# A change to a kernel

A Trainium2 kernel in raw Bass. Each change is traced through the code before it is run; then its result is given, and at the end why.

## The inputs

From the reference program:

~~~python
kernel_name = 'mk_perceiver_d1_seqx_r2_e246e9'
~~~

The reference program's inputs, by name, type and shape:

~~~text
x: float32 [8, 64, 512]
ctx_1024: float32 [8, 1601, 512]
L0_xattn_Wq: float32 [512, 512]
L0_xattn_bq: float32 [512]
L0_xattn_Wk: float32 [512, 512]
L0_xattn_bk: float32 [512]
L0_xattn_Wv: float32 [512, 512]
L0_xattn_bv: float32 [512]
L0_xattn_Wo: float32 [512, 512]
L0_xattn_bo: float32 [512]
L0_attn_Wk: float32 [512, 64]
L0_attn_Wv: float32 [512, 64]
L0_attn_Wq: float32 [8, 512, 64]
L0_attn_Wp: float32 [512, 512]
L0_attn_bp: float32 [512]
L0_ffn_rW: float32 [512, 8]
L0_ffn_rb: float32 [8]
L0_ffn_W1: float32 [8, 512, 2048]
L0_ffn_b1: float32 [8, 2048]
L0_ffn_W2: float32 [8, 2048, 512]
L0_ffn_b2: float32 [8, 512]
L0_ffn_sW1: float32 [2, 512, 2048]
L0_ffn_sb1: float32 [2, 2048]
L0_ffn_sW2: float32 [2, 2048, 512]
L0_ffn_sb2: float32 [2, 512]
~~~

## The kernel

This version passes the check below. Parts that the changes do not touch are left out, as marked.

~~~python
from contextlib import ExitStack
import concourse.bass as bass
from concourse import mybir
F32 = mybir.dt.float32
F32R = mybir.dt.float32r
BF16 = mybir.dt.bfloat16
U32 = mybir.dt.uint32
I32 = mybir.dt.int32
ALU = mybir.AluOpType
ACT = mybir.ActivationFunctionType
AX = mybir.AxisListType
P = 128
D = 512
# ... lines 14 to 28 stand in the diff
TR = 4
NR = 8
NBLK = 15
NSH = 16
NDIR = 7
NSLOT = NCH + 2 * NSH + 1
ROUTE = NCH + 15
PLACE = ROUTE + 2
# ... lines 37 to 57 stand in the diff
            early += [(i, 0)] * (slot == f) + [(i, 2)] * (slot == f + 1) + [(i, 3)] * (slot == f + 2)
            late += [(i, 1)] * (slot == f)
    return early, late
def ending(slot, lag):
    b, r = divmod(slot - (PER - 1) - lag, PER)
    return b if r == 0 and 0 <= b < NB else None
def finished(slot):
    den, nrm = [], []
    for b in range(NB):
        lag = slot - PER * b - (PER - 1)
        last = b == NB - 1
# ... lines 69 to 75 left out
def normalised_by(b):
    return 10 * min(b + 1, NB - 2) + (0, 6, 9)[max(b - (NB - 3), 0)]
def halved(slot, what):
    return next((t for t in range(3) if slot == (slot_of(t, 0) - 5, slot_of(t, 5))[what]), None)
def slot_of(t, d):
# ... lines 81 to 84 left out
    return 2 * PER * t + 2 * PER + 6 + (9 if d == 10 else d)
def tile(slot, d):
    return next((t for t in range(4) if slot_of(t, d) == slot), None)
def norm(l, t):
    return t if l == 0 else 4 + 2 * t + l - 1
def values_in(slot):
    if slot + 2 < NCH - 3:
        return slot + 2
    return slot if NCH - 3 <= slot < NCH else None
def group(slot):
    if not 0 <= slot < NCH or slot % PER % 2:
        return ()
    return (slot, slot + 1) if slot % PER < PER - 1 else (slot,)
def group_of(n):
    return group(n) or group(n - 1)
def group_before(slot):
    if slot == NCH:
        return group(NCH - 1)
    if not group(slot) or slot == 0:
        return ()
    return group(slot - 2) or group(slot - 1)
def projections():
    uses = [("k", 0, g) for g in range(4)] + [("v", 0), ("v", 1)]
    for n in range(NSLOT):
        early, late = key_groups(n)
        for d, what in STEPS:
            if tile(n, d) is not None:
                uses.append((what, tile(n, d)))
        if tile(n, 9) is not None:
            uses += [("o", tile(n, 9), b) for b in range(2)]
        uses += [("d", b) for b in finished(n)[0]]
        uses += [("k", i, g) for i, g in early + late]
# ... lines 117 to 125 stand in the diff
            return st.enter_context(nc.sbuf_tensor(name, shape, dt))
        bank = [st.enter_context(nc.psum_tensor(f"bank{i}", [P, 512], F32)) for i in range(2)]
        sc = st.enter_context(nc.psum_tensor("sc", [P, 4, 512], F32))
        bank += [sc[:, i, :] for i in range(4)]
        bank += [st.enter_context(nc.psum_tensor(f"bank{i}", [P, 512], F32)) for i in range(6, 8)]
        ident = sb("ident", [P, P])
# ... lines 132 to 134 left out
        xres = sb("xres", [P, 4, D])
        xn = sb("xn", [P, 4, D])
        with ExitStack() as over:
            xT = over.enter_context(nc.sbuf_tensor("xT", [P, 4, D], F32))
        sb("xT01", [P, 2, D])
# ... lines 140 to 145 left out
        bqs = sb("bqs", [P, 4])
        bkt = sb("bkt", [P, 4])
        bvt = sb("bvt", [P, 4, 64])
        bot = sb("bot", [P, D])
        bpt = sb("bpt", [P, D])
# ... lines 151 to 204 left out
        def sb1(name, shape, dt=F32):
            return part1.enter_context(nc.sbuf_tensor(name, shape, dt))
        wkh = sb1("wkh", [P, 4, D], F32R)
        wkl = sb1("wkl", [P, 4, D], F32R)
        wvh = sb1("wvh", [P, 4, D], F32R)
        wvl = sb1("wvl", [P, 4, D], F32R)
        cxh = sb1("cxh", [P, 2, 4, WID], F32R)
        cxl = sb1("cxl", [P, 2, 4, WID], F32R)
        ctxt = sb1("ctxt", [P, 4 * WID])
# ... lines 214 to 227 stand in the diff
        dacc = xn[:, :, :].rearrange("p (a c) n -> p a (c n)", a=2)
# ... lines 229 to 251 stand in the diff
        hTl = hl[:, :, :].rearrange("p a (b k) -> p (a b) k", b=4)
        yh = xAh[:, 0:2, :].rearrange("p b k -> p (b k)")
        yl = xAl[:, 0:2, :].rearrange("p b k -> p (b k)")
        xg = xT[:, 2:4, :].rearrange("p a (t k) -> p a t k", t=4)
        iotaw = xT[:, 0, :].bitcast(I32)
        yr = xT[:, 0:2, :]
        second = (sm, xa, bot, bpt)
        xrows = nc.dram_tensor("xrows", (4 * P, D), F32, kind="Internal").ap()
        table = nc.dram_tensor("table", (NBLK * P, 3), F32, kind="Internal").ap()
        yrows = nc.dram_tensor("yrows", (2 * 4 * P + NBLK * P, D), F32, kind="Internal").ap()
        names = (
            "wk_in wk2_in wv_in wq_in wo_in aq_in ap_in x_in bk_in small_in ctx_in rows_in zero_in table_in tab_in even_in odd_in even_out odd_out yz_in y_in out_in "
            "k_pe v_pe s_pe p_pe d_pe wo_pe xt_pe q_pe xa_pe q2_pe kv_pe s2_pe pt_pe o_pe pr_pe t3_pe gate_pe pos_pe wt_pe tg_pe "
# ... lines 265 to 271 stand in the diff
        ).split()
        s = {n: st.enter_context(nc.semaphore(n)) for n in names}
        ring_in = [st.enter_context(nc.semaphore(f"ring{i}_in")) for i in range(NR)]
        b1_in = [st.enter_context(nc.semaphore(f"b1_{k}_in")) for k in range(NBLK)]
        pj = [bank[0], bank[1]]
        uses = projections()
        use = {u: n for n, u in enumerate(uses)}
        pob = bank[6:8]
        three = ((0, 0), (0, 1), (1, 0))
        def up_bank(s_):
            return bank[2 + s_ % 2] if s_ else bank[6]
        def unit_shared(s_, kind):
            return 2 * (s_ // 2) + kind
        def unit_routed(k, q, kind):
            return 32 + 8 * k + 4 * kind + q
        def unit_split(m):
            return m if m < 32 else unit_routed(*divmod(m - 32, 4), 1)
        def slot(n):
# ... lines 290 to 295 stand in the diff
        def score_read(n, kn, hb):
            c0 = 256 * (n - group_of(n)[0])
            return sc[0:kn, 2 * hb:2 * hb + 2, c0:c0 + 256]
        def weights_view(n, kn, hb):
            return tt[0:kn, n % TR, 512 * hb:512 * hb + 512].rearrange("p (h c) -> p h c", h=2)
        def ctx_views(i):
            n, u = width(i), i % 2
            return (ctxt[:, 0:4 * n].rearrange("p (c k) -> p c k", c=4), cxh[:, u, :, 0:n], cxl[:, u, :, 0:n])
        def wait_rows(e, l, t):
            if t < 3:
                e.wait_ge(s["xa_pool"], 2 * t + l)
            else:
# ... lines 308 to 315 stand in the diff
            e.dma_start(bkt[:], bk).then_inc(s["bk_in"], 16)
            e.dma_start(xres[:], x).then_inc(s["x_in"], 16)
            e.dma_start(wvt[:], wv).then_inc(s["wv_in"], 16)
            e.dma_start(wqt[:], wq).then_inc(s["wq_in"], 16)
            for dst, src in ((bqt[:], bq), (bvt[:], bv), (bot[:], bo), (bpt[:], abp), (rbt[:], rb), (rwt[:], rw),
                             (b1s[:, 0, :], b1[8]), (b1s[:, 1, :], b1[9]), (akt[:], ak), (avt[:], av)):
                e.dma_start(dst, src).then_inc(s["small_in"], 16)
# ... lines 323 to 327 left out
            def load_shared(n):
                e_, r = divmod(n % 16, 8)
                q, kind = divmod(r, 2)
                e.dma_start(ring[slot(n)][:], (w1, w2)[kind][8 + e_, q]).then_inc(ring_in[slot(n)], 16)
            e.wait_ge(s["cl_dve"], 1)
            load_ctx(1)
            e.wait_ge(s["cl_pool"], 1)
            load_ctx(2)
            e.wait_ge(s["q_pe"], 4)
            e.dma_start(wot[:], wo).then_inc(s["wo_in"], 16)
            for n in range(NCH):
                for i in range(3, NPART):
                    if first(i - 2) - 2 == n:
                        e.wait_ge(s["cl_pool"], i - 1)
                        load_ctx(i)
                if n == 3:
                    e.wait_ge(s["zero_dve"], 2)
                    e.dma_start(table.rearrange("(p k) c -> p (k c)", p=P),
                                blank[:, :, :].rearrange("p k c -> p (k c)")).then_inc(s["zero_in"], 16)
                    e.wait_ge(s["k2_pool"], 1)
                    e.dma_start(yrows[0:8 * P, :].rearrange("(p a) (b c) -> p (a b) c", p=P, b=2),
                                K2[:, :, :].rearrange("p a k -> p (a k)").unsqueeze(1).to_broadcast([P, 16, 256])
# ... lines 350 to 355 stand in the diff
                    e.dma_start(wqt[:], aq).then_inc(s["aq_in"], 16)
                t = tile(n, 3)
                if t is not None:
                    e.wait_ge(s["q2_pe"], t + 1)
                    e.dma_start(wqt[:], ap_).then_inc(s["ap_in"], 16)
                t = tile(n, 11)
# ... lines 362 to 369 stand in the diff
                m = n - NR
                if m < 32:
                    e.wait_ge(s["wl_dve"], m + 1)
                else:
                    k, r = divmod(m - 32, 8)
                    kind, q = divmod(r, 4)
# ... lines 376 to 380 left out
            load_shared(2)
            e.wait_ge(s["v_pe"], NCH)
            for n in range(3, 5):
                load_shared(n)
            e.wait_ge(s["p_pe"], NCH)
            e.wait_ge(s["da_pool"], NCH)
            for n in range(5, 8):
                load_shared(n)
            for n in range(8, 32):
                if n == 23:
                    store_rows(3)
                if n == 11:
                    e.wait_ge(s["wo_pe"], 4)
                    e.dma_start(wqt[:], aq).then_inc(s["aq_in"], 16)
                if n == 16:
                    e.wait_ge(s["q2_pe"], 4)
                    e.dma_start(wqt[:], ap_).then_inc(s["ap_in"], 16)
                wait_slot(n)
                load_shared(n)
            e.wait_ge(s["rt_dve"], RT_INT)
            blocks = e.value_load(kint[0:1, 15:16], min_val=0, max_val=NBLK)
            def load_block(k):
                ex = e.value_load(kint[0:1, k:k + 1], min_val=0, max_val=7)
                e.dma_start(b1r[:, k, :], b1[ex]).then_inc(b1_in[k], 16)
                for kind in (0, 1):
                    for q in range(4):
                        n = unit_routed(k, q, kind)
                        wait_slot(n)
                        e.dma_start(ring[slot(n)][:], (w1, w2)[kind][ex, q]).then_inc(ring_in[slot(n)], 16)
# ... lines 410 to 426 left out
        def pool(e):
# ... lines 428 to 456 left out
            def context_lo(i):
                src, hi, lo = ctx_views(i)
                e.wait_ge(s["ch_act"], i + 1)
                e.tensor_tensor(lo, src, hi.bitcast(F32), ALU.subtract).then_inc(s["cl_pool"], 1)
            def sums(n):
                kn, w, y = chunk(n)[2], n % TR, (n // PER) % 2
                e.wait_ge(s["f_dve"], 2 * n + 2)
                if n:
                    e.wait_ge(s["da_pool"], n)
                if n % PER == 0:
                    if n >= 2 * PER:
                        e.wait_ge(s["d_pe"], n // PER - 1)
                    else:
                        e.wait_ge(s["q_pe"], 4)
                    e.tensor_copy(dacc[0:kn, y, :], tt[0:kn, w, :]).then_inc(s["da_pool"], 1)
# ... lines 472 to 477 left out
            def rows(l, t):
                e.wait_ge(s["rstd_act"], 2 * norm(l, t) + 2)
                if l == 1 and t:
                    e.wait_ge(s["rows_in"], 16 * t)
                e.tensor_scalar(xa[:], xres[:, t, :], mv[:, t, 0:1], rstd[:, t:t + 1], ALU.subtract,
                                ALU.mult).then_inc(s["xa_pool"], 1)
# ... lines 484 to 491 left out
            def output_weights_lo(t, what):
                e.wait_ge(s["woh_act"], 2 * t + what + 1)
                e.tensor_tensor(wol[:], wqt[:], woh[:].bitcast(F32), ALU.subtract).then_inc(s["wol_pool"], 1)
# ... lines 495 to 517 left out
            e.iota(iotaw, pattern=[[1, D]], base=0, channel_multiplier=0).then_inc(s["wide_pool"], 1)
# ... lines 519 to 554 left out
        def pe(e):
# ... lines 556 to 558 left out
            def take(*what):
                u = use[what]
                if u >= 2:
                    e.wait_ge(s["proj_read"], u - 1)
                return pj[u % 2]
            def first_keys():
                n = width(0)
                for h in range(2):
                    for x_, (a, b) in enumerate(((0, 0), (1, 0), (0, 1))):
# ... lines 568 to 572 left out
                        elif x_ == 1:
                            e.wait_ge(s["wkl_dve"], h + 1)
                        elif h == 0:
                            e.wait_ge(s["cl_dve"], 1)
                        for g in range(4):
                            for c in (2 * h, 2 * h + 1):
                                m = e.matmul(key_bank(0, g)[:, 0:n], (wkh, wkl)[a][:, c, g * P:(g + 1) * P],
                                             (cxh, cxl)[b][:, 0, c, 0:n], start=(x_ == 0 and c == 0),
# ... lines 581 to 583 left out
            def keys(i, g):
                u, n = i % 2, width(i)
                n += n % 2
                dst = take("k", i, g)
                if g == 0:
                    e.wait_ge(s["ch_act"], i + 1)
                    e.wait_ge(s["cl_pool"], i)
                for c in range(4):
                    for x_, (a, b) in enumerate(three):
                        m = e.matmul(dst[:, 0:n], (wkh, wkl)[a][:, c, g * P:(g + 1) * P], (cxh, cxl)[b][:, u, c, 0:n],
                                     start=(c == 0 and x_ == 0), stop=(c == 3 and x_ == 2))
                m.then_inc(s["k_pe"], 1)
            def values(n):
                i, k, kn = chunk(n)
                u = i % 2
                dst = take("v", n)
                if n == 0:
                    e.wait_ge(s["wvl_dve"], 1)
                for c in range(4):
                    for x_, (a, b) in enumerate(three):
                        m = e.matmul(dst[0:kn, :], (cxh, cxl)[a][:, u, c, k * P:k * P + kn], (wvh, wvl)[b][:, c, :],
                                     start=(c == 0 and x_ == 0), stop=(c == 3 and x_ == 2))
# ... lines 606 to 612 stand in the diff
                    e.wait_ge(s["q_act"], 4)
                for g in range(4):
                    if k == 0:
                        e.wait_ge(s["proj_read"], use["k", i, g] + 1)
                    for h in range(4):
                        r = slice(32 * h, 32 * h + 32)
                        m = e.matmul(sc[0:kn, h, c0 + 64 * g:c0 + 64 * g + 64], kk[r, u, g, k * P:k * P + kn],
                                     qc[r, g, 64 * b:64 * b + 64], start=True, stop=True)
                m.then_inc(s["s_pe"], 1)
            def weighted(n):
                kn, b = chunk(n)[2], n // PER
                head, tail = n % PER == 0, n % PER == PER - 1
                e.wait_ge(s["proj_read"], use["v", n] + 1)
                e.wait_ge(s["f_dve"], 2 * n + 2)
                if head and b >= 2:
                    e.wait_ge(s["cr_dve"], normalised_by(b - 2))
                for g in range(4):
                    for h in range(4):
                        m = e.matmul(pob[b % 2][32 * h:32 * h + 32, 64 * g:64 * g + 64],
                                     va[0:kn, n % VR, P * g + 32 * h:P * g + 32 * h + 32],
                                     tt[0:kn, n % TR, 256 * h + 64 * g:256 * h + 64 * g + 64],
                                     start=(head and g == 0), stop=(tail and g == 3), skip_group_check=True)
                m.then_inc(s["p_pe"], 1)
            def denominators(b):
                dst = take("d", b)
                e.wait_ge(s["da_pool"], PER * b + PER)
                if b == 0:
                    e.wait_ge(s["unit_pool"], 1)
                for h in range(4):
                    m = e.matmul(dst[32 * h:32 * h + 32, 0:256], unit[:], dacc[:, b % 2, 256 * h:256 * h + 256],
                                 start=True, stop=True)
                m.then_inc(s["d_pe"], 1)
            def output(t):
                dst = take("w", t)
# ... lines 647 to 658 left out
            def turn(t, dst):
                e.wait_ge(s["xn_dve"], t + 1)
                for c in range(4):
                    m = e.transpose(dst[:, c * P:(c + 1) * P], xn[:, t, c * P:(c + 1) * P], ident[:])
                m.then_inc(s["xt_pe"], 1)
            def gate(t):
                dst = take("g", t)
                e.wait_ge(s["proj_read"], use["t3", t] + 1)
# ... lines 667 to 669 left out
            def turn_third(t):
                dst = take("t3", t)
# ... lines 672 to 675 left out
            def turn_rows(t):
                dst = take("turn", t)
# ... lines 678 to 681 left out
            def self_queries(t):
                dst = take("q", t)
                e.wait_ge(s["proj_read"], use["turn", t] + 1)
# ... lines 685 to 690 left out
            def self_keys(t):
                dst = take("kv", t)
# ... lines 693 to 699 left out
            def self_scores(t):
                dst = take("sc", t)[:].rearrange("p (r m b s) -> p r m b s", r=2, m=2, b=2)
                e.wait_ge(s["proj_read"], use["kv", t] + 1)
                for b in range(2):
                    for mp in range(2):
                        c0 = 256 * b + 128 * mp
# ... lines 706 to 708 left out
            def turn_attention(t):
                dst = take("pt", t)
# ... lines 711 to 714 left out
                for hp in range(4):
                    m = e.transpose(dst[:, P * hp:P * hp + P], sm[:, P * hp:P * hp + P], ident[:])
                m.then_inc(s["pt_pe"], 1)
            def attended(t, b):
                dst = take("o", t, b)
                r = slice(64 * b, 64 * b + 64)
                e.wait_ge(s["proj_read"], use["pt", t] + 1)
                pv = pT.rearrange("p (h x t) -> p x h t", h=4, x=2)
                for x_ in range(2):
                    m = e.matmul(dst[64 * x_:64 * x_ + 64, 0:256], V2[r, 0:64], pv[r, x_, :, :], start=True, stop=True)
                m.then_inc(s["o_pe"], 1)
            def self_output(t):
                dst = take("pr", t)
                e.wait_ge(s["proj_read"], use["o", t, 1] + 1)
                if t == 3:
                    e.wait_ge(s["ap_in"], 64)
                    for hp in range(4):
                        m = e.matmul(dst[:], oT[:, P * hp:P * hp + P], wqt[:, hp, :], start=(hp == 0), stop=(hp == 3))
                else:
                    e.wait_ge(s["wol_pool"], 2 * t + 2)
                    for x_, (o_, w_) in enumerate(((oTh, woh), (oTh, wol), (oTl, woh))):
                        for hp in range(4):
                            m = e.matmul(dst[:], o_[:, P * hp:P * hp + P], w_[:, hp, :], start=(x_ == 0 and hp == 0),
                                         stop=(x_ == 2 and hp == 3))
                m.then_inc(s["pr_pe"], 1)
            e.wait_ge(s["ones_dve"], 1)
# ... lines 741 to 756 stand in the diff
                p, r = divmod(s_, NSH)
                un = unit_shared(s_, 0)
                if s_ % 2 == 0:
                    e.wait_ge(s["wl_dve"], un + 1)
                if s_ >= 2:
                    e.wait_ge(s["ge_act"], s_ - 1)
                elif s_ == 1:
                    e.wait_ge(s["f_dve"], 2 * NCH)
                else:
                    e.wait_ge(s["cr_dve"], normalised_by(NB - 2))
# ... lines 767 to 770 left out
                for i in range(2):
                    dst, k_ = up_bank(s_)[:, 256 * i:256 * i + 256], 0
                    col = 256 * (s_ % 2) + 128 * i
                    for c in range(4):
                        for w_, x_ in ((wsh, xh), (wsh, xl), (wsl, xh)):
                            m = e.matmul(dst, w_[un % 3][:, 512 * c + col:512 * c + col + 128], x_[p][:, c, :],
# ... lines 777 to 779 left out
            def shared_down(s_):
                p, r = divmod(s_, NSH)
                un = unit_shared(s_, 1)
                if s_ % 2 == 0:
                    e.wait_ge(s["wl_dve"], un + 1)
                e.wait_ge(s["hd_dve"], 2 * s_ + 2)
                if s_ == 0:
                    e.wait_ge(s["f_dve"], 2 * NCH)
                elif s_ == NSH:
                    e.wait_ge(s["cr_dve"], normalised_by(NB - 1))
                for i in range(2):
                    for t in range(2):
                        c0 = 256 * i + P * t
# ... lines 793 to 797 left out
            def positions():
                e.wait_ge(s["rt_dve"], RT_SEL8)
                e.wait_ge(s["proj_read"], len(uses))
# ... lines 801 to 829 left out
            for n in range(NSLOT):
                early, late = key_groups(n)
# ... lines 832 to 885 left out
            def routed(k):
                y = k % 2
                for q in range(4):
# ... lines 889 to 897 left out
                    e.wait_ge(ring_in[slot(un)], ring_value(un))
                    if q == 0:
                        e.wait_ge(s["xg_dve"], k + 1)
                    for jj in range(4):
                        for c in range(4):
                            m = e.matmul(bank[q % 2][:, P * jj:P * jj + P],
                                         ring[slot(un)][:, 512 * c + P * jj:512 * c + P * jj + P], xg[:, y, c, :],
# ... lines 905 to 910 left out
                elif k <= NDIR:
                    e.wait_ge(s["yh_act"], k)
                for q in range(4):
# ... lines 914 to 916 left out
                    for jj in range(4):
                        j = 4 * q + jj
                        for x_, (h_, w_) in enumerate(((hTh, wsh), (hTh, wsl), (hTl, wsh))):
                            m = e.matmul(bank[2][:], h_[:, j, :], w_[r_ % 3][:, 512 * jj:512 * jj + 512],
# ... lines 921 to 928 left out
                routed(k)
            rest(NE)
            e.wait_ge(s["last_dve"], 1)
            scattered("end_pe")
        def act(e):
# ... lines 934 to 941 stand in the diff
                e.copy(hi, src).then_inc(s["ch_act"], 1)
            def root(l, t):
                e.wait_ge(s["bn_dve"], 2 * norm(l, t) + 2)
                e.activation(sd[:, t:t + 1], mv[:, t, 1:2], ACT.Ln, bias=epsb[:, 0:1]).then_inc(s["rstd_act"], 1)
                e.wait_ge(s["rstd_act"], 2 * norm(l, t) + 1)
                e.activation(rstd[:, t:t + 1], sd[:, t:t + 1], ACT.Exp, scale=-0.5).then_inc(s["rstd_act"], 1)
            def turned(t, src):
                e.wait_ge(s["xt_pe"], t + 1)
                e.copy(xT[:, :, t * P:(t + 1) * P],
                       src[:].rearrange("p (c k) -> p c k", c=4)).then_inc(s["xt_act"], 1)
            def exponentials(t, half):
                e.wait_ge(s["sm_dve"], 2 * t + 2)
                for a in range(4 * half, 4 * half + 4):
                    m = e.activation(smv[:, a, :], smv[:, a, :], ACT.Exp, bias=mx[:, a:a + 1],
                                     accum_out=rs[:, a:a + 1])
                m.then_inc(s["exp_act"], 1)
            def split_hi(t):
                e.wait_ge(s["proj_read"], use["t3", t] + 1)
                if t == 2:
                    e.wait_ge(s["v_pe"], NCH)
                e.copy(xh[t // 2][:, :, P * (t % 2):P * (t % 2) + P], xaT[:]).then_inc(s["xh_act"], 1)
            def output_weights_hi(t, what):
                e.wait_ge(s[("wo_in", "ap_in")[what]], 16 * (t + 1))
                if what:
                    e.wait_ge(s["wo_pe"], t + 1)
                elif t:
                    e.wait_ge(s["pr_pe"], t)
                e.copy(woh[:], wqt[:]).then_inc(s["woh_act"], 1)
# ... lines 970 to 977 stand in the diff
                e.copy(wsh[m % 3][:], ring[slot(un)][:]).then_inc(s["wh_act"], 1)
            def gelu(s_):
                e.wait_ge(s["hu_pe"], s_ + 1)
                if s_ >= 2:
                    e.wait_ge(s["hd_dve"], 2 * (s_ - 2) + 2)
                elif s_ == 0:
                    e.wait_ge(s["s_pe"], NCH)
                for i in range(2):
                    m = e.activation(hr[:, s_ % 2, 256 * i:256 * i + 256], up_bank(s_)[:, 256 * i:256 * i + 256],
                                     ACT.Gelu, bias=b1s[:, s_ % NSH // 8, 2 * (s_ % 8) + i:2 * (s_ % 8) + i + 1])
                m.then_inc(s["ge_act"], 1)
            e.preload_act_table_set("natural_log_exp_and_others")
            e.wait_ge(s["wk_in"], 16)
            e.copy(wkh[:, 0:2, :], wkt[:, 0:2, :]).then_inc(s["wkh_act"], 1)
            context_hi(0)
# ... lines 993 to 1002 stand in the diff
            e.wait_ge(s["bqs_dve"], 1)
# ... lines 1004 to 1010 stand in the diff
                    kn = chunk(m)[2]
                    if m >= TR:
                        e.wait_ge(s["da_pool"], m - TR + 1)
                        e.wait_ge(s["p_pe"], m - TR + 1)
                    e.wait_ge(s["s_pe"], group(n)[-1] + 1)
# ... lines 1016 to 1018 left out
                for m in group(n):
                    w, kn = m % TR, chunk(m)[2]
                    for hb in range(2):
                        r = slice(512 * hb, 512 * hb + 512)
                        e.wait_ge(s["t_act"], 2 * m + hb + 1)
                        e.activation(tt[0:kn, w, r], tt[0:kn, w, r], ACT.Ln, bias=1.0).then_inc(s["ln_act"], 1)
                    for hb in range(2):
                        r = slice(512 * hb, 512 * hb + 512)
                        e.wait_ge(s["ln_act"], 2 * m + hb + 1)
                        e.activation(tt[0:kn, w, r], tt[0:kn, w, r], ACT.Exp, scale=-1.0).then_inc(s["ex_act"], 1)
                for i in range(2, NPART):
                    if first(i - 1) - 2 == n:
                        context_hi(i)
                if tile(n, 0) is not None:
                    root(1, tile(n, 0))
# ... lines 1034 to 1036 left out
                if tile(n, 11) is not None:
                    root(2, tile(n, 11))
# ... lines 1039 to 1059 left out
                if n == PLACE + 2:
                    e.wait_ge(s["wt_pe"], 1)
                    e.copy(wT, bank[1][:, 0:P]).then_inc(s["wT_act"], 1)
            e.wait_ge(s["rt_dve"], RT_INT)
            blocks = e.value_load(kint[0:1, 15:16], min_val=0, max_val=NBLK)
            def routed(k):
                y = k % 2
                for q in range(4):
# ... lines 1068 to 1075 left out
                    for jj in range(4):
                        j = 4 * q + jj
                        m = e.activation(hg[:, q % 2, P * jj:P * jj + P], bank[q % 2][:, P * jj:P * jj + P], ACT.Gelu,
                                         bias=b1r[:, k, j:j + 1])
# ... lines 1080 to 1088 left out
                e.activation(yr[:, y, :] if k < NDIR else yh, bank[2][:], ACT.Identity, scale=tab[:, k, 1:2]).then_inc(s["yh_act"], 1)
# ... lines 1090 to 1105 left out
        def vector(e):
            def keys(i, g):
# ... lines 1108 to 1111 left out
                if i >= 2 and g == 0:
                    e.wait_ge(s["s_pe"], first(i - 2) + chunks_of(i - 2))
                e.tensor_scalar(kk[:, u, g, 0:n], key_bank(i, g)[:, 0:n], bkt[:, g:g + 1], None,
                                ALU.add).then_inc(s["proj_read"], 1)
            def values(n):
                kn = chunk(n)[2]
                e.wait_ge(s["v_pe"], n + 1)
                if n >= VR:
                    e.wait_ge(s["p_pe"], n - VR + 1)
                e.tensor_copy(va[0:kn, n % VR, :], pj[use["v", n] % 2][0:kn, :]).then_inc(s["proj_read"], 1)
            def weights(n, hb):
                kn, t_ = chunk(n)[2], weights_view(n, chunk(n)[2], hb)
                e.wait_ge(s["ex_act"], 2 * n + hb + 1)
                e.scalar_tensor_tensor(t_, score_read(n, kn, hb), 0.0, t_, ALU.max, ALU.add).then_inc(s["f_dve"], 1)
            def stats_of(l, t):
                e.bn_stats(stats[:, t, :], xres[:, t, :]).then_inc(s["bn_dve"], 1)
                e.wait_ge(s["bn_dve"], 2 * norm(l, t) + 1)
                e.bn_aggr(mv[:, t, :], stats[:, t, :]).then_inc(s["bn_dve"], 1)
            def rows(l, t):
                e.wait_ge(s["rstd_act"], 2 * norm(l, t) + 2)
                if l == 1:
                    e.wait_ge(s["rows_in"], 16 * t)
                e.tensor_scalar(xa[:] if l else xn[:, t, :], xres[:, t, :], mv[:, t, 0:1], rstd[:, t:t + 1],
                                ALU.subtract, ALU.mult).then_inc(s["xa_dve" if l else "xn_dve"], 1)
            def turned(t, src):
                e.wait_ge(s["xt_pe"], t + 1)
                e.tensor_copy(xT[:, :, t * P:(t + 1) * P],
                              src[:].rearrange("p (c k) -> p c k", c=4)).then_inc(s["xt_dve"], 1)
            def rows_turned(t):
                e.wait_ge(s["xa_pe"], t + 1)
                e.wait_ge(s["xl_pool"], t)
                e.tensor_copy(pT, pj[use["turn", t] % 2][:]).then_inc(s["proj_read"], 1)
            def self_queries(t):
                e.wait_ge(s["q2_pe"], t + 1)
                e.tensor_copy(Q2[:].rearrange("p (b h t) -> p b h t", b=2, h=4),
                              pj[use["q", t] % 2][:].rearrange("p (h b t) -> p b h t", b=2, h=4)).then_inc(s["proj_read"], 1)
            def self_keys(t):
                src = pj[use["kv", t] % 2]
# ... lines 1150 to 1155 left out
                e.tensor_copy(V2[:], src[:, P:2 * P]).then_inc(s["proj_read"], 1)
            def masked(t):
# ... lines 1158 to 1160 left out
                e.scalar_tensor_tensor(smv, pj[use["sc", t] % 2][:].rearrange("p (a s) -> p a s", s=64), ASCALE,
                                       mask[:].unsqueeze(1).to_broadcast([P, 8, 64]), ALU.mult,
                                       ALU.add).then_inc(s["proj_read"], 1)
                e.wait_ge(s["proj_read"], use["sc", t] + 1)
# ... lines 1165 to 1174 left out
            def attention_turned(t):
                e.wait_ge(s["pt_pe"], t + 1)
                e.tensor_copy(pT, pj[use["pt", t] % 2][:]).then_inc(s["proj_read"], 1)
            def attended(t, b):
                ov = oT[:].rearrange("p (h b t) -> p h b t", h=4, b=2)
                e.wait_ge(s["o_pe"], 2 * t + b + 1)
                src = pj[use["o", t, b] % 2][:, 0:256].rearrange("p (h t) -> p h t", h=4)
                if t == 3:
                    e.tensor_copy(ov[:, :, b, :], src).then_inc(s["proj_read"], 1)
                else:
                    hv = oTh[:].rearrange("p (h b t) -> p h b t", h=4, b=2)[:, :, b, :]
                    lv = oTl[:].rearrange("p (h b t) -> p h b t", h=4, b=2)[:, :, b, :]
                    e.tensor_copy(hv, src).then_inc(s["oh_dve"], 1)
                    e.wait_ge(s["oh_dve"], 2 * t + b + 1)
                    e.tensor_tensor(lv, src, hv.bitcast(F32), ALU.subtract).then_inc(s["proj_read"], 1)
            def self_output(t):
                e.wait_ge(s["pr_pe"], t + 1)
                e.wait_ge(s["bp_pool"], t + 1)
                e.tensor_tensor(xres[:, t, :], pj[use["pr", t] % 2][:], xres[:, t, :],
                                ALU.add).then_inc(s["proj_read"], 1)
            def third_turned(t):
                e.wait_ge(s["t3_pe"], t + 1)
                e.tensor_copy(pT, pj[use["t3", t] % 2][:]).then_inc(s["proj_read"], 1)
# ... lines 1198 to 1202 left out
            def gated(t):
                e.wait_ge(s["gate_pe"], t + 1)
                e.tensor_tensor(gates[:, t, :], pj[use["g", t] % 2][:, 0:8], rbt[:], ALU.add).then_inc(s["proj_read"], 1)
# ... lines 1206 to 1209 left out
            def hidden(s_):
                e.wait_ge(s["ge_act"], s_ + 1)
                if s_ >= 4:
                    e.wait_ge(s["dn_pe"], s_ - 3)
                elif s_ == 0:
                    e.wait_ge(s["p_pe"], NCH)
                e.tensor_scalar(hh[:, s_ % 4, :], hr[:, s_ % 2, :], 0.5, None, ALU.mult).then_inc(s["hd_dve"], 1)
                e.wait_ge(s["hd_dve"], 2 * s_ + 1)
                e.scalar_tensor_tensor(hl[:, s_ % 4, :], hr[:, s_ % 2, :], 0.5, hh[:, s_ % 4, :].bitcast(F32), ALU.mult,
                                       ALU.subtract).then_inc(s["hd_dve"], 1)
            def denominators(b):
# ... lines 1221 to 1223 left out
                e.tensor_copy(rden, pj[use["d", b] % 2][:, 0:256]).then_inc(s["proj_read"], 1)
            def normalised(b, g, n):
                y, c0 = b % 2, (normalised_by(b - 1) if b else 0) + (5 if b < NB - 2 else 3) * (g // 2)
                gs = slice(g, g + n)
                rd = rden[:, 64 * g:64 * (g + n)].rearrange("p (g q) -> p g q", g=n)
                e.wait_ge(s["proj_read"], use["d", b] + 1)
                e.wait_ge(s["p_pe"], PER * b + PER)
                e.reciprocal(rd, rd).then_inc(s["cr_dve"], 1)
                e.wait_ge(s["cr_dve"], c0 + 1)
# ... lines 1233 to 1236 left out
                e.wait_ge(s["cr_dve"], c0 + 2)
                qs = slice(64 * y, 64 * y + 64)
                if b >= NB - 2:
# ... lines 1240 to 1242 left out
                e.wait_ge(s["cr_dve"], c0 + 3)
                e.tensor_copy(cTh[:, gs, qs], cU[:, y, gs, :]).then_inc(s["cr_dve"], 1)
                e.wait_ge(s["cr_dve"], c0 + 4)
                e.tensor_tensor(cTl[:, gs, qs], cU[:, y, gs, :], cTh[:, gs, qs].bitcast(F32),
                                ALU.subtract).then_inc(s["cr_dve"], 1)
            def output(t):
                e.wait_ge(s["wo_pe"], t + 1)
# ... lines 1250 to 1258 stand in the diff
                e.wait_ge(s["wkh_act"], c + 1)
                e.tensor_tensor(wkl[:, 2 * c:2 * c + 2, :], wkt[:, 2 * c:2 * c + 2, :],
                                wkh[:, 2 * c:2 * c + 2, :].bitcast(F32), ALU.subtract).then_inc(s["wkl_dve"], 1)
                if c == 0:
# ... lines 1263 to 1277 stand in the diff
            e.tensor_scalar(bqs[:], bqt[:], XSCALE, None, ALU.mult).then_inc(s["bqs_dve"], 1)
            for t in range(4):
                e.tensor_tensor(xres[:, t, :], xres[:, t, :], bot[:], ALU.add).then_inc(s["xr_dve"], 1)
            e.wait_ge(s["iota_pool"], 6)
            e.tensor_copy(iota8[:], iotai[:, 0:8]).then_inc(s["iota_dve"], 1)
# ... lines 1283 to 1285 left out
            e.tensor_copy(kio[:], iotai[:, P:P + 120].rearrange("p (k e) -> p k e", e=8)).then_inc(s["iota_dve"], 1)
# ... lines 1287 to 1293 left out
            def experts_chosen():
                e.wait_ge(s["proj_read"], use["g", 3] + 1)
# ... lines 1296 to 1315 left out
            def block_starts():
# ... lines 1317 to 1322 left out
                src = nbk[:, 1, :]
                for n_, d in enumerate((1, 2, 4)):
                    step(e.tensor_copy(ends[:, n_, 0:d], src[:, 0:d]))
                    step(e.tensor_tensor(ends[:, n_, d:8], src[:, d:8], src[:, 0:8 - d], ALU.add))
                    src = ends[:, n_, :]
# ... lines 1328 to 1352 left out
            def added(t, src):
                e.tensor_tensor(xres[:, t, :], xres[:, t, :], src, ALU.add).then_inc(s["add_dve"], 1)
# ... lines 1355 to 1358 left out
            def fetched(k):
# ... lines 1360 to 1363 left out
                e.tensor_copy(xg[:, y, :, :],
                              bank[3 if k else 1][:].rearrange("p (c k) -> p c k", c=4)).then_inc(s["xg_dve"], 1)
            for n in range(NSLOT):
                early, late = key_groups(n)
# ... lines 1368 to 1372 left out
                if t is not None:
                    if t == 0:
                        e.wait_ge(s["xr_dve"], 4)
                    output(t)
                    e.wait_ge(s["proj_read"], use["w", t] + 1)
# ... lines 1378 to 1393 left out
                if t is not None:
                    self_output(t)
                    e.wait_ge(s["proj_read"], use["pr", t] + 1)
# ... lines 1397 to 1485 left out
            for t in range(4):
                e.wait_ge(s["end_pe"], t + 1)
                e.tensor_tensor(xres[:, t, :], bank[4 + t][:], xres[:, t, :], ALU.add).then_inc(s["sum_dve"], 1)
# ... lines 1489 to 1494 left out
def kernel(**inputs):
# ... lines 1496 to 1498 left out
    a = {k: np.asarray(v) for k, v in inputs.items()}
    c = np.ascontiguousarray
    def rows(w):
        return c(w.reshape(4, P, -1).transpose(1, 0, 2))
    def spread(v):
# ... lines 1504 to 1511 stand in the diff
    arrays["bk"] = c(a["L0_xattn_bk"].reshape(4, P).T)
    arrays["wv"] = rows(a["L0_xattn_Wv"].T)
    arrays["bv"] = c(np.broadcast_to(a["L0_xattn_bv"].reshape(4, P).T[:, :, None], (P, 4, 64)))
    arrays["wo"] = rows(a["L0_xattn_Wo"].T)
    arrays["bo"] = spread(a["L0_xattn_bo"])
    arrays["ak"] = rows(np.concatenate([a["L0_attn_Wk"]] * 2, axis=1))
    arrays["av"] = rows(np.concatenate([a["L0_attn_Wv"]] * 2, axis=1))
    arrays["aq"] = rows(a["L0_attn_Wq"].transpose(1, 0, 2).reshape(D, D))
    arrays["ap_"] = rows(a["L0_attn_Wp"].reshape(4, 2, 64, D).transpose(1, 0, 2, 3).reshape(D, D))
    arrays["abp"] = spread(a["L0_attn_bp"])
    arrays["rw"] = rows(a["L0_ffn_rW"])
    arrays["rb"] = spread(a["L0_ffn_rb"])
    w1 = np.concatenate([a["L0_ffn_W1"], a["L0_ffn_sW1"]])
    arrays["w1"] = c(w1.reshape(10, 4, P, 4, 512).transpose(0, 3, 2, 1, 4)).reshape(10, 4, P, 2048)
    b1 = np.concatenate([a["L0_ffn_b1"], a["L0_ffn_sb1"]])
    arrays["b1"] = c(b1.reshape(10, 16, P).transpose(0, 2, 1))
    w2 = np.concatenate([a["L0_ffn_W2"], a["L0_ffn_sW2"]])
    arrays["w2"] = c(w2.reshape(10, 4, 4, P, 512).transpose(0, 1, 3, 2, 4)).reshape(10, 4, P, 2048)
    arrays["b2"] = c(np.concatenate([a["L0_ffn_b2"], a["L0_ffn_sb2"]]))
    nc = bacc.Bacc("TRN2", target_bir_lowering=False, num_devices=1)
    args = {k: nc.dram_tensor("in_" + k, v.shape, mybir.dt.from_np(v.dtype), kind="ExternalInput").ap()
            for k, v in arrays.items()}
    o = nc.dram_tensor("out_0", (4, P, D), F32, kind="ExternalOutput").ap()
    build(nc, out=o, **args)
    r = run(nc, [{"in_" + k: v for k, v in arrays.items()}], core_ids=[0])
    return r.results[0]["out_0"].reshape(NB, NQ, D)
~~~

## The check

Each version is built for the chip and then run in the instruction-level simulator with its race detector on. The run must end, and the outputs must be finite and agree with the reference within bounds. A version can fail by a data race, a semaphore race, a deadlock, NaN or inf, wrong values, a read of memory that it has not written, or a refusal by the build. The simulator fills memory that was never written with NaN and refuses most reads of bytes that still belong to an earlier tile. The race detector takes semaphore waits and drains, with what follows from them, as order. Queue order serves between TensorE's matmuls and transposes, except in the row-tile case below; on another engine it does not order a compute instruction's write after an earlier compute instruction's read, whatever the distance. It also counts as data races, when nothing orders them, two engines on one PSUM bank and 32-partition quadrant, reads included; two matmuls from different row tiles of one tiling mode into one bank and quadrant; and two Pool instructions in which different Q7 cores both read or both write the same 16 partitions, the cores being counted from each operand's start partition. A wait on an engine's compute instruction covers its earlier compute instructions. Most reads of SBUF or PSUM bytes last written under another tensor's name are refused, padding included.

## Change 1, to the kernel above

~~~diff
--- before.py
+++ after.py
@@ -14,15 +14,16 @@
 NB = 8
 NQ = 64
 SKV = 1601
-PARTS = [(0, 256), (256, 256), (512, 256), (768, 256), (1024, 256), (1280, 321)]
-NPT = len(PARTS)
-WID = 322
+SPANS = ((0, 512), (512, 512), (1024, 256), (1280, 321))
+HALVES = ((0, 256), (256, 256))
+PARTS = [(b, s_) for b in range(8) for s_ in (HALVES + SPANS[1:] if b == 0 else SPANS)]
+WID = 512
 EPS = 1e-5
 XSCALE = float(32) ** -0.5
 ASCALE = float(512) ** -0.5
 NE = 8
 HID = 2048
-NPART = NPT * NB
+NPART = len(PARTS)
 PER = 13
 NCH = PER * NB
 VR = 4
@@ -37,21 +38,23 @@
 STEPS = ((0, "w"), (2, "turn"), (3, "q"), (4, "kv"), (5, "sc"), (8, "pt"), (11, "pr"), (13, "t3"), (14, "g"))
 LAST_TILE = (0, 1, 2, 3, 4, 5, 5, 6, 7, 8, 8, 9, 10, 11, 12)
 def first(i):
-    return PER * (i // NPT) + 2 * (i % NPT)
+    b, (k0, n) = PARTS[i]
+    return PER * b + k0 // P
 def chunks_of(i):
-    return 3 if i % NPT == NPT - 1 else 2
+    return -(-width(i) // P)
 def width(i):
-    return PARTS[i % NPT][1]
+    return PARTS[i][1][1]
 def chunk(n):
-    b, r = divmod(n, PER)
-    q = min(r // 2, NPT - 1)
-    k = r - 2 * q
-    return b * NPT + q, k, min(P, PARTS[q][1] - k * P)
+    i = max(j for j in range(NPART) if first(j) <= n)
+    k = n - first(i)
+    return i, k, min(P, width(i) - k * P)
 def key_groups(slot):
     early, late = [], []
     for i in range(1, NPART):
         f = first(i - 1)
-        if chunks_of(i - 1) == 2:
+        if chunks_of(i - 1) == 4:
+            early += [(i, slot - f)] * (0 <= slot - f < 4)
+        elif chunks_of(i - 1) == 2:
             early += [(i, 0)] * (slot == f) + [(i, 2)] * (slot == f + 1)
             late += [(i, 1)] * (slot == f) + [(i, 3)] * (slot == f + 1)
         else:
@@ -117,9 +120,9 @@
         if values_in(n) is not None:
             uses.append(("v", values_in(n)))
     return uses
-def build(nc, x, ctx0, ctx1, ctx2, ctx3, ctx4, ctx5, wq, bq, wk, bk, wv, bv, wo, bo, ak, av, aq, ap_, abp, rw, rb,
+def build(nc, x, ctx0, ctx1, ctx2, ctx3, wq, bq, wk, bk, wv, bv, wo, bo, ak, av, aq, ap_, abp, rw, rb,
           w1, b1, w2, b2, out):
-    ctxs = [ctx0, ctx1, ctx2, ctx3, ctx4, ctx5]
+    ctxs = {SPANS[i]: c for i, c in enumerate((ctx0, ctx1, ctx2, ctx3))}
     st = ExitStack()
     with st:
         def sb(name, shape, dt=F32):
@@ -214,14 +217,13 @@
         kk = sb1("kk", [P, 2, 4, WID])
         va = sb1("va", [P, VR, D])
         qc = sb1("qc", [P, 4, D])
-        sb1("pad2", [P, 200])
+        tt = sb1("tt", [P, TR, 1024])
         with ExitStack() as over:
             wqt = over.enter_context(nc.sbuf_tensor("wqt", [P, 4, D], F32))
         wot = wqt
         wol = sb1("wol", [P, 4, D], F32R)
         woh = sb1("woh", [P, 4, D], F32R)
         unit = sb1("unit", [P, 32])
-        tt = sb1("tt", [P, TR, 1024])
         part1.close()
         wkt = tt[:, 0:2, :].rearrange("p a (c n) -> p (a c) n", c=2)
         wvt = qc
@@ -229,23 +231,25 @@
         cU = xT[:, 0, :].rearrange("p (a g q) -> p a g q", a=2, g=4)
         rden = xT[:, 1, 0:256]
         cT = xT[:, 2, :].rearrange("p (g q) -> p g q", g=4)
-        wsh1, wsl1 = sb("wsh1", [P, 2048], F32R), sb("wsl1", [P, 2048], F32R)
-        early_ring = [sb(f"ring{i}", [P, 2048]) for i in range(3, 5)]
-        wsh2, wsl2 = sb("wsh2", [P, 2048], F32R), sb("wsl2", [P, 2048], F32R)
+        wsh0, wsl0 = sb("wsh0", [P, 2048], F32R), sb("wsl0", [P, 2048], F32R)
+        ring3, ring4 = sb("ring3", [P, 2048]), sb("ring4", [P, 2048])
+        wsh2, wsh1 = sb("wsh2", [P, 2048], F32R), sb("wsh1", [P, 2048], F32R)
+        wsl2, wsl1 = sb("wsl2", [P, 2048], F32R), sb("wsl1", [P, 2048], F32R)
+        ring1, ring2 = sb("ring1", [P, 2048]), sb("ring2", [P, 2048])
+        hr = sb("hr", [P, 2, D])
         xBh = sb("xBh", [P, 4, 256], F32R)
-        xBl = sb("xBl", [P, 4, 256], F32R)
-        ring2 = sb("ring2", [P, 2048])
         hh = sb("hh", [P, 4, D], F32R)
         hl = sb("hl", [P, 4, D], F32R)
-        hr = sb("hr", [P, 2, D])
+        ring5, ring7 = sb("ring5", [P, 2048]), sb("ring7", [P, 2048])
         xr = sb("xr", [P, 2, D])
         GT = sb("GT", [P, 1, D], F32R)
         iota512 = sb("iota512", [P, D])
-        ring1 = sb("ring1", [P, 2048])
+        ring6 = sb("ring6", [P, 2048])
         sb("pad1", [P, 32])
-        late_ring = [sb(f"ring{i}", [P, 2048]) for i in range(5, 8)]
-        ring = [sb("ring0", [P, 2048]), ring1, ring2] + early_ring + late_ring
-        wsh, wsl = [sb("wsh0", [P, 2048], F32R), wsh1, wsh2], [sb("wsl0", [P, 2048], F32R), wsl1, wsl2]
+        ring0 = sb("ring0", [P, 2048])
+        xBl = sb("xBl", [P, 4, 256], F32R)
+        ring = [ring0, ring1, ring2, ring3, ring4, ring5, ring6, ring7]
+        wsh, wsl = [wsh0, wsh1, wsh2], [wsl0, wsl1, wsl2]
         xh, xl = (xAh, xBh), (xAl, xBl)
         hg = hr
         hTh = hh[:, :, :].rearrange("p a (b k) -> p (a b) k", b=4)
@@ -265,7 +269,7 @@
             "b2_pe hu_pe dn_pe ru_pe rd_pe sc_pe end_pe "
             "wkh_act wvh_act ch_act t_act ln_act ex_act rstd_act xt_act q_act "
             "exp_act woh_act xh_act gap_act wT_act ge_act wh_act rg_act yh_act "
-            "pad_dve eps_dve iota_dve ones_dve wkl_dve wvl_dve cl_dve bqs_dve xr_dve proj_read f_dve "
+            "eps_dve iota_dve ones_dve wkl_dve wvl_dve cl_dve bqs_dve xr_dve proj_read f_dve "
             "cr_dve bn_dve xn_dve xa_dve xt_dve sm_dve oh_dve nrm_dve xl_dve rt_dve hd_dve "
             "zero_dve wide_dve wl_dve xg_dve gt_dve rh_dve yl_dve add_dve last_dve sum_dve "
             "const_pool mask_pool iota_pool unit_pool cl_pool da_pool k2_pool bp_pool wide_pool xa_pool nm_pool wol_pool xl_pool"
@@ -290,6 +294,7 @@
             return n % NR
         def ring_value(n):
             return 16 * (n // NR + 1)
+        QUERY = (6, 7, 4, 5)
         def key_bank(i, g):
             return pj[use["k", i, g] % 2] if i else bank[(0, 1, 4, 5)[g]]
         RT_DIFF, RT_SEL8, RT_W, RT_INT, RT_POS, RT_PAY, RT_TAB = 9, 13, 20, 36, 38, 46, 47
@@ -308,8 +313,10 @@
                 e.wait_ge(s["xa_dve"], l)
         def sync(e):
             def load_ctx(i):
+                b, span = PARTS[i]
                 n = width(i)
-                e.dma_start(ctxt[:, 0:4 * n], ctxs[i % NPT][i // NPT]).then_inc(s["ctx_in"], 16)
+                src = ctx0[0, :, 4 * span[0]:4 * (span[0] + n)] if span in HALVES else ctxs[span][b]
+                e.dma_start(ctxt[:, 0:4 * n], src).then_inc(s["ctx_in"], 16)
             e.dma_start(wkt[:, 0:2, :], wk[:, 0:2, :]).then_inc(s["wk_in"], 16)
             load_ctx(0)
             e.dma_start(wkt[:, 2:4, :], wk[:, 2:4, :]).then_inc(s["wk2_in"], 16)
@@ -350,6 +357,9 @@
                                 ).then_inc(s["yz_in"], 16)
                 if n == NCH - 12:
                     load_shared(0)
+                if n == NCH - 5:
+                    e.wait_ge(s["cl_pool"], NPART - 1)
+                    load_shared(1)
                 t = tile(n, 0)
                 if t is not None:
                     e.wait_ge(s["wo_pe"], t + 1)
@@ -362,8 +372,6 @@
                 if t is not None:
                     e.wait_ge(s["pr_pe"], t + 1)
                     e.dma_start(wot[:], wo).then_inc(s["wo_in"], 16)
-                    if t == 2:
-                        load_shared(1)
                 if tile(n, 12) is not None:
                     store_rows(tile(n, 12))
             def wait_slot(n):
@@ -606,7 +614,7 @@
                 m.then_inc(s["v_pe"], 1)
             def scores(n):
                 i, k, kn = chunk(n)
-                u, b, c0 = i % 2, i // NPT, 256 * (n - group_of(n)[0])
+                u, b, c0 = i % 2, n // PER, 256 * (n - group_of(n)[0])
                 if n >= 2:
                     e.wait_ge(s["f_dve"], 2 * group_of(n)[0])
                 else:
@@ -741,16 +749,27 @@
             warm(60, bank[7])
             first_keys()
             e.wait_ge(s["const_pool"], 2)
-            for t in range(4):
-                turn(t, bank[(2, 3, 6, 7)[t]])
+            def queries(g, h):
+                for c in range(4):
+                    m = e.matmul(bank[QUERY[g]][:, 256 * h:256 * h + 256], wqt[:, c, g * P:(g + 1) * P],
+                                 xT[:, c, 256 * h:256 * h + 256], start=(c == 0), stop=(c == 3))
+                if h:
+                    m.then_inc(s["q_pe"], 1)
+            for t in range(2):
+                turn(t, bank[2 + t])
             e.wait_ge(s["wq_in"], 16)
             e.wait_ge(s["xt_act"], 2)
-            e.wait_ge(s["xt_dve"], 2)
+            for g in range(2):
+                queries(g, 0)
+            for t in range(2, 4):
+                turn(t, bank[t])
+            e.wait_ge(s["proj_read"], use["k", 0, 3] + 1)
+            for g in range(2, 4):
+                queries(g, 0)
+            e.wait_ge(s["xt_act"], 3)
+            e.wait_ge(s["xt_dve"], 1)
             for g in range(4):
-                dst = bank[(6, 7, 2, 3)[g]]
-                for c in range(4):
-                    m = e.matmul(dst[:], wqt[:, c, g * P:(g + 1) * P], xT[:, c, :], start=(c == 0), stop=(c == 3))
-                m.then_inc(s["q_pe"], 1)
+                queries(g, 1)
             for n in range(2):
                 values(n)
             def shared_up(s_):
@@ -934,8 +953,6 @@
             def context_hi(i):
                 src, hi, lo = ctx_views(i)
                 e.wait_ge(s["ctx_in"], 16 * (i + 1))
-                if i == 0:
-                    e.wait_ge(s["pad_dve"], 4)
                 if i >= 2:
                     e.wait_ge(s["k_pe"], 4 * (i - 2) + 4)
                     e.wait_ge(s["v_pe"], first(i - 2) + chunks_of(i - 2))
@@ -970,8 +987,10 @@
             def weights_hi(m):
                 un = unit_split(m)
                 e.wait_ge(ring_in[slot(un)], ring_value(un))
-                if m == 1:
+                if m == 0:
                     e.wait_ge(s["k_pe"], 4 * NPART)
+                elif m == 1:
+                    e.wait_ge(s["v_pe"], first(NPART - 1))
                 elif m == 2:
                     e.wait_ge(s["v_pe"], NCH)
                 wait_weights(e, m)
@@ -993,10 +1012,13 @@
             e.wait_ge(s["wk2_in"], 16)
             e.copy(wkh[:, 2:4, :], wkt[:, 2:4, :]).then_inc(s["wkh_act"], 1)
             e.wait_ge(s["eps_dve"], 1)
-            for t in range(4):
+            for t in range(2):
                 root(0, t)
-            turned(0, bank[2])
-            turned(2, bank[6])
+            for t in range(2):
+                turned(t, bank[2 + t])
+            for t in range(2, 4):
+                root(0, t)
+            turned(2, bank[2])
             e.wait_ge(s["wv_in"], 16)
             e.copy(wvh[:], wvt[:]).then_inc(s["wvh_act"], 1)
             context_hi(1)
@@ -1004,7 +1026,7 @@
             e.wait_ge(s["wvl_dve"], 1)
             for g in range(4):
                 e.wait_ge(s["q_pe"], g + 1)
-                e.activation(qc[:, g, :], bank[(6, 7, 2, 3)[g]][:], ACT.Identity, bias=bqs[:, g:g + 1],
+                e.activation(qc[:, g, :], bank[QUERY[g]][:], ACT.Identity, bias=bqs[:, g:g + 1],
                              scale=XSCALE).then_inc(s["q_act"], 1)
             for n in range(NSLOT):
                 for m in group(n):
@@ -1250,9 +1272,6 @@
                 e.tensor_tensor(xres[:, t, :], pj[use["w", t] % 2][:], xres[:, t, :],
                                 ALU.add).then_inc(s["proj_read"], 1)
             e.memset(ones[:], 1.0).then_inc(s["ones_dve"], 1)
-            for t_ in (cxh, cxl):
-                for u in range(2):
-                    e.memset(t_[:, u, :, 321:322].bitcast(F32), 0.0).then_inc(s["pad_dve"], 1)
             e.memset(epsb[:], EPS).then_inc(s["eps_dve"], 1)
             src, hi, lo = ctx_views(0)
             for c in range(2):
@@ -1263,15 +1282,14 @@
                     e.wait_ge(s["ch_act"], 1)
                     e.tensor_tensor(lo, src, hi.bitcast(F32), ALU.subtract).then_inc(s["cl_dve"], 1)
             e.wait_ge(s["x_in"], 16)
-            for t in range(4):
-                stats_of(0, t)
-                if t:
-                    rows(0, t - 1)
-            rows(0, 3)
-            turned(1, bank[3])
-            turned(3, bank[7])
+            for h in range(2):
+                for t in range(2 * h, 2 * h + 2):
+                    stats_of(0, t)
+                for t in range(2 * h, 2 * h + 2):
+                    rows(0, t)
             for g in range(4):
                 keys(0, g)
+            turned(3, bank[3])
             e.wait_ge(s["wvh_act"], 1)
             e.tensor_tensor(wvl[:], wvt[:], wvh[:].bitcast(F32), ALU.subtract).then_inc(s["wvl_dve"], 1)
             e.wait_ge(s["small_in"], 224)
@@ -1504,8 +1522,9 @@
         return c(np.broadcast_to(v.reshape(1, -1), (P, v.size)))
     ctxT = a["ctx_1024"].transpose(0, 2, 1).reshape(NB, 4, P, SKV).transpose(0, 2, 1, 3)
     arrays = {"x": c(a["x"].reshape(4, P, D).transpose(1, 0, 2))}
-    for i, (k0, n) in enumerate(PARTS):
+    for i, (k0, n) in enumerate(SPANS):
         arrays[f"ctx{i}"] = c(ctxT[:, :, :, k0:k0 + n]).reshape(NB, P, 4 * n)
+    arrays["ctx0"][0] = ctxT[0, :, :, 0:512].reshape(P, 4, 2, 256).transpose(0, 2, 1, 3).reshape(P, 2048)
     arrays["wq"] = rows(a["L0_xattn_Wq"].T)
     arrays["bq"] = c(a["L0_xattn_bq"].reshape(4, P).T)
     arrays["wk"] = rows(a["L0_xattn_Wk"].T)
~~~

### Trace

1. Hunks in order.
 - PARTS becomes (block, span) pairs: block 0 has five parts, the others four. NPART = 33, WID = 512, and first, chunks_of, width, chunk and key_groups are rewritten.
 - build takes ctx0 to ctx3, held in a dict.
 - part1 moves `tt` before `wqt` and drops pad2.
 - The overlay order of wsh, wsl, ring, hr, xBh and xBl changes.
 - pad_dve is dropped; QUERY = (6, 7, 4, 5).
 - load_ctx picks halves for block 0; ring1's load moves to slot NCH-5 = 99.
 - scores uses n // PER.
 - PE splits the queries into column halves; weights_hi has new waits.
 - ACT and DVE preludes are reordered; the 321 pad memsets go.
 - The host repacks ctx0[0].

2. Index functions. Block 0 parts start at 0, 2, 4, 8, 10 with 2, 2, 4, 2, 3 chunks. Block 1 parts 5 to 8 start at 13, 17, 21, 23. Part 32 starts at 91 + 10 = 101 with 3 chunks, ending at 103. All boundaries are even within the block, so no pair from group() straddles parts. keys(32, ·) fall in slots 99 and 100. A four-chunk predecessor gives one group per slot at f to f+3, the last being slot first(i)-1, just as the two-chunk case ends at f+1.

3. Is context ready in time, or does a cycle form? context_hi(i) runs at ACT slot first(i-1)-2 and waits `v_pe` for first(i-1), that is values(first(i-1)-1), issued at PE slot first(i-1)-3. Part 2: slot 0, v_pe 2, from the prelude. Part 6: slot 11, v_pe 13, issued at PE slot 10, and k_pe 20, keys(4), done by slot 9. Part 32: slot 97, v_pe 99, PE slot 96. load_ctx(i) at first(i-2)-2: i=3 at 0, i=6 at 8, i=32 at 93. Each precedes its reader, and `cl_pool` >= i-1 guards the single ctxt. No cycle appears.

4. Who writes column 321 now? keys rounds 321 up to 322 and reads cxh/cxl[:, u, c, 321]. The 321-wide parts are 4, 8, ..., 32, all u = 0. Parts 2, 6, ..., 30 are the 512-wide ones immediately before in u = 0, and they write columns 0 to 511 of both buffers under the same names. The value is finite and belongs to a product column that the DVE `keys` never copies to kk, since its n is `width(i)` = 321. The removed memset is replaced by real data.

5. Host and DMA. ctx0[0] is (P, half, c, 256), so half h lies at 1024·h, and the slice 4·span[0] to 4·(span[0]+256) gives 0:1024 and 1024:2048. The other parts use `ctxs[span][b]`, 4n wide. Signature and array names match. A 512-column key output is 2 KiB, one bank, which the Trainium skill's PSUM page gives as the limit.

6. Overlay in bytes from part1's base.
 - Part1: wkh 0, wkl 8192, wvh 16384, wvl 24576, cxh 32768, cxl 49152, ctxt 65536, kk 73728, va 90112, qc 98304, tt 106496, wqt/wol 122880, woh 131072, unit 139264, end 139392.
 - Later names: wsh0 on wkh, wsl0 on wkl, ring3/4 on wvh/wvl, wsh2 and wsh1 on cxh u0 and u1, wsl2 and wsl1 on cxl u0 and u1.
 - ring1 on ctxt, ring2 on kk u0, hr and xBh on kk u1, hh on va, hl on qc, ring5/7 on tt, ring6 on woh, pad1 on unit; ring0 and xBl beyond.
 - End 139392 + 8192 + 4096 = 151680. The old end: 127104 + 3·8192 = 151680. No growth.

7. Guards for each overlay.
 - ring1: `cl_pool` >= 32 is context_lo(32), which follows context_hi(32); ctxt has no later reader.
 - ring2: lines 376-380 are left out. The old ring2 (57344 to 65536) already crossed both halves of kk, so its guard had to cover the score reads there.
 - ring5/7: p_pe and da_pool at NCH.
 - ring6 on woh: self_output(2) is the last reader, since t == 3 uses wqt; sync passed pr_pe 3 long before.
 - hr: gelu(0) waits s_pe NCH, covering kk.
 - xBh: split_hi(2) waits v_pe NCH; kk u1 is last read by scores(100), which PE issues before values(103).
 - hh and hl: p_pe NCH covers va and the earlier qc reads.

8. Does weights_hi guard its new targets? m = 0 waits k_pe 132 = 4·33, every key matmul, and wsl0 follows through wh_act. m = 1 waits v_pe 101: part 31, the last u = 1 part, ends at chunk 100. m = 2 waits v_pe 104. Could m = 0 now wait too early in the ACT queue? k_pe 132 comes at PE slot 100, and the ACT slot that calls weights_hi(0) is left out. The old m = 1 waited for the same PE slot. shared_up(0) waits on block 6's normalisation, so a call near NCH is plausible. This remains an open risk.

9. Prelude by hand.
 - DVE: stats 0, 1; rows 0, 1; stats 2, 3; rows 2, 3; keys(0, 0..3); turned(3).
 - ACT: roots 0, 1; turned 0, 1; roots 2, 3; turned 2.
 - rows(1) needs rstd_act 4, given before any turned. ACT turned(1) needs xt_pe 2, which needs xn_dve 2. rows(2) needs rstd_act 6, after turned(1), while stats 2 does not wait. PE turns 2 and 3 need xn_dve 4. turned(3) needs xt_pe 4. It runs through.

10. Prelude banks. Turns 0 and 1 write banks 2 and 3. PE waits `xt_act` 2 before reusing them for turns 2 and 3, so ACT's reads are over. queries(2, 0) and (3, 0) write banks 4 and 5 after `proj_read` 4, so DVE's key reads are over. Second halves wait xt_act 3 and xt_dve 1, both reached. `start` on the second half clears the bank's bits but not data, per the Trainium skill's PSUM page; the first half's group is finished, so its sums stand. q_pe comes only with h = 1, so ACT never reads a bank during its writes. Banks 4 and 5 pass to scores behind q_act 4; banks 2 and 3 behind the xt waits. xT writes for columns 256 to 511 do not meet the first-half reads.

11. Sync at slot 99 waits for cl_pool 32. That needs ACT slot 97 and ctx 32, loaded at slot 93, so nothing later in sync is needed first. wot for tile 2 is handled at slot 95, before it.

12. No fault is established. The riskiest new access is wsh0 written over wkh, closed by `e.wait_ge(s["k_pe"], 4 * NPART)`; its only doubt is a stall, if the hidden ACT slot is early. The forecast is a pass.

Verdict before the run: it passes the check (chance of passing: 77 in 100).

### Result

The version passed the check. It also gave the right result on a Trainium2 chip.

## Why change 1 passed

A near version failed with a data race:

~~~text
RaceCondition: Single-core race (core 0)
WRITE(cxh) without proper synchronization with prior op READ(cxh) which is PE instruction #870, but this WRITE is only synchronized with PE instructions through #812.
Prior Instruction I-1032 :  PE Matmult out=[dt.float32@bank0_set:[[512, 65], [1, 512]]] in=[dt.float32r@wvl_set:[[2048, 128], [1, 512]], dt.float32r@cxh_set+256:[[4096, 128], [1, 65]]] start_tensor_calc=False stop_tensor_calc=False tile_size=(128, 128) tile_position=(0, 0) 
Current Instruction I-13456 : ACT TensorCopy wait:S[v_pe]>=12 out=[dt.float32r@cxh_set:[[4096, 128], [1, 2048]]] in=[dt.float32@ctxt_set:[[2048, 128], [1, 2048]]]  update:S[ch_act]++1
~~~

From that version to this one:

~~~diff
--- before.py
+++ after.py
@@ -42,5 +42,5 @@
     return PER * b + k0 // P
 def chunks_of(i):
-    return -(-(width(i) - 65) // P) if width(i) % P else width(i) // P
+    return -(-width(i) // P)
 def width(i):
     return PARTS[i][1][1]
~~~

The riskiest place is reuse of a context half. `context_hi(i)` overwrites half `i % 2` after `e.wait_ge(s["v_pe"], first(i - 2) + chunks_of(i - 2))`, so `chunks_of` must count every chunk that reads that half.

Part 4 is 321 wide and starts at chunk 10. `-(-width(i) // P)` gives 3: chunks 10, 11 and 12, the last of 65 rows. Part 6 therefore waits for 13 and covers `values(12)`.

The near version subtracted 65 from such a width and got 2, so part 6 waited for 12. Its message shows this: the ACT copy of 2048 elements waits `S[v_pe]>=12`, ordered only after PE #812, while PE #870 reads `cxh_set+256` with 65 rows, which is k = 2, offset 2·128, in `values(12)`. `cxh` is half 0 for both parts.

The rule is from the code's wait and the architecture page of the Trainium skill: engines run in parallel and synchronize only through semaphores. The passing kernel before the change returned 3 for the last part of each block. The DVE `keys` wait on `s_pe` uses the same sum, so it was likely one short as well (not run). The near version's effect on a chip is not run.

The trace in hindsight. Step 3 holds the deciding figures, part 6 at `v_pe 13` and `values(first(i-1)-1)`, recounted as 10 + 3. It used them to ask about a cycle, not whether the write to `cxh` is late enough; step 12 then named `wsh0` over `wkh` as the riskiest access. So the real risk was computed but not weighed.

The pass settles step 8's doubt: the ACT slot of `weights_hi(0)` causes no deadlock. Steps 7, 8 and 11 rested partly on left-out lines: the guard of ring2, the body of `output`, the users of wsl0 and part of `slot_of`.

To carry over. When a change recuts the parts of a double-buffered input, check that the count used in the reuse wait includes the short tail chunk, by computing the wait value for the first part that overwrites a part with such a tail.
